# A change to a kernel

A Trainium2 kernel in Tile. Each change is traced through the code before it is run; then its result is given, and at the end why.

## The inputs

From the reference program:

~~~python
kernel_name = 'mk_seq_postln_d4_jaxref_r4_6b13e6'
~~~

The reference program's inputs, by name, type and shape:

~~~text
L0_attn_x: float32 [2, 1024, 1024]
L0_attn_Wqk_w: float32 [256, 1024]
L0_attn_Wqk_b: float32 [256]
L0_attn_Wv_w: float32 [128, 1024]
L0_attn_Wv_b: float32 [128]
L0_attn_Wo_w: float32 [1024, 128]
L0_attn_Wo_b: float32 [1024]
L0_ffn_up: float32 [16, 64, 256]
L0_ffn_down: float32 [16, 256, 64]
L0_ffn_perm: int32 [1024]
L1_attn_conv_w: float32 [3, 1024, 768]
L1_attn_conv_b: float32 [768]
L1_attn_wq: float32 [256, 16, 64]
L1_attn_bq: float32 [16, 64]
L1_attn_wk: float32 [256, 16, 64]
L1_attn_bk: float32 [16, 64]
L1_attn_wv: float32 [256, 16, 64]
L1_attn_bv: float32 [16, 64]
L1_attn_wo: float32 [16, 64, 256]
L1_attn_bo: float32 [256]
L1_attn_proj_w: float32 [256, 1024]
L1_attn_proj_b: float32 [1024]
L1_ffn_weight: float32 [1024, 1024]
L1_ffn_bias: float32 [1024]
L1_ffn_gate_w: float32 [8, 1024]
L1_ffn_in_channel_scale: float32 [8, 1024]
L1_ffn_out_channel_scale: float32 [8, 1024]
L2_attn_in_proj_w: float32 [1024, 4096]
L2_attn_conv_w: float32 [2048, 4]
L2_attn_conv_b: float32 [2048]
L2_attn_x_proj_w: float32 [96, 2048]
L2_attn_dt_proj_w: float32 [2048, 64]
L2_attn_dt_bias: float32 [2048]
L2_attn_A_log: float32 [2048, 16]
L2_attn_D_param: float32 [2048]
L2_attn_out_proj_w: float32 [1024, 2048]
L2_attn_dt_ln_w: float32 [64]
L2_attn_B_ln_w: float32 [16]
L2_attn_C_ln_w: float32 [16]
L2_ffn_w_packed: int32 [1024, 512]
L2_ffn_w_scales: float32 [1024, 8]
L2_ffn_perm: int32 [1024]
L2_ffn_bias: float32 [1024]
L3_attn_Wqkv: float32 [1024, 768]
L3_attn_bqkv: float32 [768]
L3_attn_Wo: float32 [256, 1024]
L3_attn_bo: float32 [1024]
L3_ffn_base_W: float32 [1024, 1024]
L3_ffn_base_b: float32 [1024]
L3_ffn_router_W: float32 [15, 1024]
L3_ffn_router_b: float32 [15]
L3_ffn_A: float32 [8, 16, 1024]
L3_ffn_B: float32 [8, 1024, 16]
L3_ffn_expert_map: int32 [15]
~~~

## The kernel

This version passes the check below. Parts that the changes do not touch are left out, as marked.

~~~python
import math
from contextlib import ExitStack
import concourse.bass as bass
import concourse.tile as tile
from concourse import mybir
from concourse.masks import make_identity
F = mybir.dt.float32
I = mybir.dt.int32
R = mybir.dt.float32r
AF = mybir.ActivationFunctionType
ALU = mybir.AluOpType
AX = mybir.AxisListType
PSUM = bass.MemoryType.PSUM
DRAM = bass.MemoryType.DRAM
P = 128
B = 2
S = 1024
D = 1024
NT = S // P
KD = D // P
HALF = 512
WB = 8
class Net:
    def __init__(self, ctx, tc, ins, out):
        self.tc, self.nc, self.i, self.out = tc, tc.nc, ins, out
        nc = self.nc
        self.const = ctx.enter_context(tc.tile_pool(name="const", bufs=1))
        self.wp = ctx.enter_context(tc.tile_pool(name="wp", bufs=WB))
        self.bp = ctx.enter_context(tc.tile_pool(name="bp", bufs=2))
        self.sp = ctx.enter_context(tc.tile_pool(name="sp", bufs=3))
        self.pp = ctx.enter_context(tc.tile_pool(name="pp", bufs=8, space=PSUM))
        self.dp = ctx.enter_context(tc.tile_pool(name="dp", bufs=1, space=DRAM))
# ... lines 33 to 35 left out
        self.x = c.tile([P, NT, D], F, name="x")
        self.xT = c.tile([P, KD, S + 2], F, name="xT")
        nc.gpsimd.memset(self.xT[:, :, 0:1], 0.0)
        nc.gpsimd.memset(self.xT[:, :, S + 1 : S + 2], 0.0)
        self.ident = c.tile([P, P], F, name="ident")
        make_identity(nc, self.ident)
        self.eps5 = c.tile([P, 1], F, name="eps5")
        nc.gpsimd.memset(self.eps5, 1e-5)
        self.eps6 = c.tile([P, 1], F, name="eps6")
        nc.gpsimd.memset(self.eps6, 1e-6)
        self.one = c.tile([P, 1], F, name="one")
        nc.gpsimd.memset(self.one, 1.0)
        self.sel = c.tile([P, 4, 32], F, name="sel")
        nc.sync.dma_start(self.sel, self.i["l2_sel"])
    def nm(self, s):
        self.count += 1
        return f"{s}_{self.count}"
    def ps(self):
        return self.pp.tile([P, HALF], F, tag="ps", name=self.nm("ps"))
    def small(self, shape, tag, dtype=F):
        return self.sp.tile(shape, dtype, tag=tag, name=self.nm(tag))
    def w(self, src=None, rows=P):
        t = self.wp.tile([P, 1024], F, tag="w", name=self.nm("w"))
        if src is not None:
            n = src.shape[-1]
            self.nc.sync.dma_start(t[:rows, :n], src)
        return t
    def param(self, pool, name, shape, dtype=F):
        t = pool.tile(shape, dtype, name=self.nm(name))
        self.nc.sync.dma_start(t, self.i[name])
        return t
    def row(self, name):
        t = self.bp.tile([P, D], F, tag="row", name=self.nm("row"))
        self.nc.sync.dma_start(t, self.i[name].partition_broadcast(P))
        return t
    def evac(self, out, in_):
        self.evacs += 1
        if self.evacs % 2:
            self.nc.vector.tensor_copy(out, in_)
        else:
            self.nc.scalar.copy(out, in_)
    def mm(self, out, pairs):
        n = len(pairs)
        for j, (lhsT, rhs) in enumerate(pairs):
            self.nc.tensor.matmul(out, lhsT, rhs, start=j == 0, stop=j == n - 1)
    def xcols(self, k, t0, n):
        return self.xT[:, k, 1 + t0 : 1 + t0 + n]
    def load_x(self, b):
        for tt in range(NT):
            self.nc.sync.dma_start(self.x[:, tt, :], self.i["x"][b, tt * P : (tt + 1) * P, :])
            self.to_xT(tt)
    def to_xT(self, tt):
        nc = self.nc
        for g in range(2):
            p = self.ps()
            for j in range(4):
                k = 4 * g + j
                nc.tensor.transpose(p[:, j * P : (j + 1) * P], self.x[:, tt, k * P : (k + 1) * P], self.ident)
            self.evac(
                self.xT[:, 4 * g : 4 * g + 4, 1 + tt * P : 1 + (tt + 1) * P],
                p.rearrange("p (k t) -> p k t", k=4),
            )
    def add_row(self, row):
        for tt in range(NT):
            self.nc.gpsimd.tensor_tensor(self.x[:, tt, :], self.x[:, tt, :], row, ALU.add)
    def add_x(self, tt, half, p):
        xs = self.x[:, tt, half * HALF : (half + 1) * HALF]
        self.nc.vector.tensor_tensor(xs, xs, p, ALU.add)
    def ln(self, tt):
        nc = self.nc
        st = self.small([P, 2, 6], "st")
        for h in range(2):
            nc.vector.bn_stats(st[:, h, :], self.x[:, tt, h * HALF : (h + 1) * HALF])
        mv = self.small([P, 2], "mv")
        nc.vector.bn_aggr(mv, st.rearrange("p a b -> p (a b)"))
        sd = self.small([P, 1], "sd")
        nc.scalar.activation(sd, mv[:, 1:2], AF.Sqrt, bias=self.eps5)
        rs = self.small([P, 1], "rs")
        nc.vector.reciprocal(rs, sd)
        nc.vector.tensor_scalar(self.x[:, tt, :], self.x[:, tt, :], mv[:, 0:1], rs, ALU.subtract, ALU.mult)
    def softmax_rows(self, t, shape, tag):
        nc = self.nc
        p, a, n = shape
        m = self.small([p, a], tag + "m")
        nc.vector.tensor_reduce(m, t, AX.X, ALU.max)
        nc.vector.tensor_tensor(t, t, m.unsqueeze(2).to_broadcast(shape), ALU.subtract)
        nc.scalar.activation(t, t, AF.Exp)
        s = self.small([p, a], tag + "s")
        nc.vector.tensor_reduce(s, t, AX.X, ALU.add)
        r = self.small([p, a], tag + "r")
        nc.vector.reciprocal(r, s)
        nc.vector.tensor_tensor(t, t, r.unsqueeze(2).to_broadcast(shape), ALU.mult)
    def l0_attn(self, b):
# ... lines 129 to 131 left out
        row = self.row("l0_bo")
        self.add_row(row)
        with self.tc.tile_pool(name=self.nm("l0a"), bufs=1) as lp, self.tc.tile_pool(name=self.nm("l0pt"), bufs=2) as ptp:
            bias = self.param(lp, "l0_bqkv", [P, 3])
            qT = lp.tile([P, 2, S], F, name=self.nm("qT"))
            kT = lp.tile([P, 2, S], F, name=self.nm("kT"))
            v = lp.tile([P, NT, 8, 32], F, name=self.nm("v"))
            ao = lp.tile([P, NT, P], F, name=self.nm("ao"))
# ... lines 140 to 143 left out
            nmax = [lp.tile([P, P], F, name=self.nm("nmax")) for _ in range(4)]
            for t in nmax:
                nc.gpsimd.memset(t, 0.0)
            for th in range(2):
                ts = slice(th * HALF, (th + 1) * HALF)
                for s, dst in ((0, qT), (1, kT), (2, v)):
# ... lines 150 to 153 left out
                    st = ptp.tile([P, HALF], F, tag="st", bufs=4, name=self.nm("st"))
# ... lines 155 to 166 left out
            for th in range(2):
# ... lines 168 to 191 left out
                for g in range(2):
                    po = self.ps()
                    for kt in range(NT):
# ... lines 195 to 204 left out
                        pt = ptp.tile([P, 4, HALF], F, tag="pt", bufs=3, name=self.nm("pt"))
# ... lines 206 to 215 left out
                    oT = ptp.tile([P, HALF], F, tag="oT", name=self.nm("oT"))
# ... lines 217 to 223 left out
                    on = ptp.tile([P, 16, 16], F, tag="on", name=self.nm("on"))
# ... lines 225 to 236 left out
                for tt in range(4 * th, 4 * th + 4):
                    p = self.ps()
                    nc.tensor.transpose(p[:, :P], ao[:, tt, :], self.ident)
                    aoT = ptp.tile([P, P], F, tag="aoT", name=self.nm("aoT"))
# ... lines 241 to 247 left out
    def l0_ffn(self, b):
# ... lines 249 to 251 left out
        xd = self.dp.tile([D, S], F, name=self.nm("xd"))
        yd = self.dp.tile([D, S], F, name=self.nm("yd"))
        with self.tc.tile_pool(name=self.nm("l0f"), bufs=1) as lp, self.tc.tile_pool(name=self.nm("l0g"), bufs=2) as gp:
# ... lines 255 to 257 left out
            for j in range(KD):
                t = lp.tile([P, S], F, tag="t", bufs=9, name=self.nm("t"))
# ... lines 260 to 262 left out
                o = gp.tile([P, S], F, tag="o", name=self.nm("o"))
                for th in range(2):
                    po = self.ps()
                    gl = gp.tile([P, 2, 2, HALF], F, tag="g", bufs=3, name=self.nm("g"))
# ... lines 267 to 297 left out
            for k in range(KD):
                t = lp.tile([P, S], F, tag="t", bufs=9, name=self.nm("t"))
# ... lines 300 to 311 left out
    def l1_attn(self, b):
        nc, i = self.nc, self.i
        row = self.row("l1_projb")
        self.add_row(row)
        with self.tc.tile_pool(name=self.nm("l1a"), bufs=1) as lp, self.tc.tile_pool(name=self.nm("l1s"), bufs=2) as spool:
# ... lines 317 to 320 left out
            mask = lp.tile([P, P], F, name=self.nm("mask"))
# ... lines 322 to 326 left out
            qkv = lp.tile([P, 6, S], F, name=self.nm("qkv"))
# ... lines 328 to 342 left out
            for th in range(2):
                ts = slice(th * HALF, (th + 1) * HALF)
                qh = lp.tile([P, 8, HALF], F, tag="qh", name=self.nm("qh"))
                kh = lp.tile([P, 8, HALF], F, tag="kh", name=self.nm("kh"))
                vh = lp.tile([P, 4, D], F, tag="vh", name=self.nm("vh"))
# ... lines 348 to 392 left out
                o2 = spool.tile([P, 2, HALF], F, tag="o2", bufs=1, name=self.nm("o2"))
# ... lines 394 to 417 left out
    def l1_softmax(self, p, mask, spool):
        nc = self.nc
        s = spool.tile([P, 4, P], F, tag="s", bufs=4, name=self.nm("s"))
# ... lines 421 to 423 left out
        nm = self.small([P, 4], "l1m")
        nc.vector.tensor_reduce(nm, s, AX.X, ALU.max, negate=True)
# ... lines 426 to 436 left out
        pt = spool.tile([P, HALF], F, tag="pt", bufs=4, name=self.nm("pt"))
        nc.vector.tensor_copy(pt, p)
        return pt
    def l1_ffn(self, b):
        nc, i = self.nc, self.i
        row = self.row("l1_fb")
        self.add_row(row)
        with self.tc.tile_pool(name=self.nm("l1f"), bufs=1) as lp, self.tc.tile_pool(name=self.nm("l1t"), bufs=2) as tp:
# ... lines 445 to 447 left out
            ws = lp.tile([P, KD, D], R, name=self.nm("ws"))
# ... lines 449 to 454 left out
            rt = lp.tile([P, NT, 8], F, name=self.nm("rt"))
            nc.vector.tensor_copy(rt, p[:, :64].rearrange("p (t e) -> p t e", e=8))
            self.softmax_rows(rt, [P, NT, 8], "l1f")
            rT = lp.tile([8, S], F, name=self.nm("rT"))
# ... lines 459 to 463 left out
            for th in range(2):
                hi = lp.tile([P, KD, HALF], R, tag="hi", name=self.nm("hi"))
                lo = lp.tile([P, KD, HALF], R, tag="lo", name=self.nm("lo"))
# ... lines 467 to 475 left out
                for q in range(4):
                    tt = 4 * th + q
                    for nh in range(2):
# ... lines 479 to 481 left out
                        os = tp.tile([P, HALF], F, tag="os", name=self.nm("os"))
                        nc.scalar.copy(os, p)
                        p = self.ps()
                        self.mm(
                            p, [(t[:, k, q * P : (q + 1) * P], ws[:, k, ns]) for k in range(KD) for t in (hi, lo)]
                        )
                        nc.vector.tensor_tensor(os, os, p, ALU.mult)
                        self.add_x(tt, nh, os)
                    self.ln(tt)
                    self.to_xT(tt)
    def l2_attn(self, b):
        nc, i = self.nc, self.i
        NCH, N, NR = 16, 16, 64
        NF = NR + 2 * N
        with (
            self.tc.tile_pool(name=self.nm("l2a"), bufs=1) as lp,
            self.tc.tile_pool(name=self.nm("l2q"), bufs=3) as qp,
            self.tc.tile_pool(name=self.nm("l2t"), bufs=2) as tp,
        ):
            cw = self.param(lp, "l2_convw", [P, NCH, 4])
            cb = self.param(lp, "l2_convb", [P, NCH])
            dtb = self.param(lp, "l2_dtb", [P, NCH])
            dpar = self.param(lp, "l2_D", [P, NCH])
            A = self.param(lp, "l2_Alog", [P, NCH * N])
            nc.scalar.activation(A, A, AF.Exp)
            nc.vector.tensor_scalar(A, A, -1.0, None, ALU.mult)
            lnw = lp.tile([P, NF], F, name=self.nm("lnw"))
            nc.sync.dma_start(lnw, i["l2_lnw"].partition_broadcast(P))
            wx = lp.tile([P, NCH * NF], F, name=self.nm("wx"))
            for j in range(2):
                nc.sync.dma_start(wx[:, j * 8 * NF : (j + 1) * 8 * NF], i["l2_xp"][j])
            wd = [self.w(i["l2_dtw"][j], NR) for j in range(2)]
            hist = lp.tile([P, NCH, 3], F, name=self.nm("hist"))
            nc.gpsimd.memset(hist, 0.0)
            hst = lp.tile([P, NCH * N], F, name=self.nm("hst"))
            def tmp(tag, bufs=2, n=HALF):
                return tp.tile([P, n], F, tag=tag, bufs=bufs, name=self.nm(tag))
            def dram(tag, n=HALF):
                return [self.dp.tile([P, n], F, name=self.nm(tag)) for _ in range(NCH)]
            xcd, szd, ddd, yd = [[dram(t, n) for _ in range(2)] for t, n in
                                 (("xcd", HALF), ("szd", HALF), ("ddd", 2 * HALF), ("yd", HALF))]
            px = {}
            def l2_in(u, c):
                u0 = u * HALF
                w = self.w(i["l2_in"][c])
                p = self.ps()
                self.mm(p, [(w[:, k * P : (k + 1) * P], self.xcols(k, u0, HALF)) for k in range(KD)])
                xp = tmp("xp", n=HALF + 3)
                nc.gpsimd.tensor_copy(xp[:, 0:3], hist[:, c, :])
                nc.scalar.copy(xp[:, 3:], p)
                nc.gpsimd.tensor_copy(hist[:, c, :], xp[:, HALF:])
                w = self.w(i["l2_in"][16 + c])
                p = self.ps()
                self.mm(p, [(w[:, k * P : (k + 1) * P], self.xcols(k, u0, HALF)) for k in range(KD)])
                acc = tmp("xo")
                nc.scalar.activation(acc, xp[:, 0:HALF], AF.Identity, scale=cw[:, c, 0:1], bias=cb[:, c : c + 1])
                for k in range(1, 4):
                    nc.vector.scalar_tensor_tensor(
                        acc, xp[:, k : k + HALF], cw[:, c, k : k + 1], acc, ALU.mult, ALU.add
                    )
                nc.scalar.activation(acc, acc, AF.Silu)
                nc.sync.dma_start(xcd[u][c][:], acc)
                sz = tmp("zo")
                nc.scalar.activation(sz, p, AF.Silu)
                nc.sync.dma_start(szd[u][c][:], sz)
                if c == 0:
                    px[u] = self.ps()
                nc.tensor.matmul(
                    px[u][:NF, :], wx[:, c * NF : (c + 1) * NF], acc, start=c == 0, stop=c == NCH - 1
                )
            def l2_norm(u):
                raw = tmp("xo")
                nc.scalar.copy(raw[:NF, :], px[u][:NF, :])
                p = self.ps()
                for tt in range(4):
                    nc.tensor.transpose(
                        p[:, tt * NF : (tt + 1) * NF], raw[:NF, tt * P : (tt + 1) * P], self.ident[:NF, :NF]
                    )
                pT = self.ps()
                pn = tmp("pn", 1, 4 * NF)
                nc.scalar.activation(pn, p[:, : 4 * NF], AF.Square)
                ss = self.small([P, 4, 3], "ss")
                parts = ((0, NR), (NR, N), (NR + N, N))
                pnv, pv = [t.rearrange("p (t f) -> p t f", f=NF) for t in (pn, p[:, : 4 * NF])]
                for j, (lo, n) in enumerate(parts):
                    nc.vector.tensor_reduce(ss[:, :, j], pnv[:, :, lo : lo + n], AX.X, ALU.add)
                nc.scalar.activation(ss[:, :, 0:1], ss[:, :, 0:1], AF.Sqrt, bias=self.eps6, scale=1.0 / NR)
                nc.scalar.activation(ss[:, :, 1:3], ss[:, :, 1:3], AF.Sqrt, bias=self.eps6, scale=1.0 / N)
                rr = self.small([P, 4, 3], "rr")
                nc.vector.reciprocal(rr, ss)
                for tt in range(4):
                    for j, (lo, n) in enumerate(parts):
                        nc.vector.scalar_tensor_tensor(
                            pnv[:, tt, lo : lo + n], pv[:, tt, lo : lo + n], rr[:, tt, j : j + 1],
                            lnw[:, lo : lo + n], ALU.mult, ALU.mult,
                        )
                    nc.tensor.transpose(pT[:NF, tt * P : (tt + 1) * P], pnv[:, tt, :], self.ident)
                dbc = tp.tile([NF, HALF], F, tag="dbc", bufs=1, name=self.nm("dbc"))
                nc.vector.tensor_copy(dbc, pT[:NF, :])
                bcd = self.dp.tile([2 * N, HALF], F, name=self.nm("bcd"))
                nc.sync.dma_start(bcd[:], dbc[NR:NF, :])
                br, cr = tmp("br", 1), tmp("cr", 1)
                for t, r0 in ((br, 0), (cr, N)):
                    nc.sync.dma_start(t, bcd[r0 : r0 + N, :].unsqueeze(1).to_broadcast([N, 8, HALF]))
                return dbc, br, cr
            def l2_dt(u, c, dbc):
                p = self.ps()
                nc.tensor.matmul(
                    p, wd[c // 8][:NR, (c % 8) * P : (c % 8 + 1) * P], dbc[0:NR, :], start=True, stop=True
                )
                xc = tmp("xi")
                nc.sync.dma_start(xc, xcd[u][c][:])
                e, one, lg = tmp("e", 1), tmp("one", 1), tmp("lg", 1)
                dd = tmp("dd", n=2 * HALF)
                dt, dtx = dd[:, 0:HALF], dd[:, HALF:]
                nc.scalar.activation(e, p, AF.Abs, bias=dtb[:, c : c + 1])
                nc.scalar.activation(e, e, AF.Exp, scale=-1.0)
                nc.vector.tensor_scalar(dt, p, dtb[:, c : c + 1], 0.0, ALU.add, ALU.max)
                nc.scalar.activation(one, e, AF.Identity, bias=self.one)
                nc.scalar.activation(lg, one, AF.Ln)
                nc.vector.scalar_tensor_tensor(e, one, 1.0, e, ALU.subtract, ALU.subtract)
                nc.gpsimd.tensor_tensor(lg, lg, e, ALU.subtract)
                nc.gpsimd.tensor_tensor(dt, dt, lg, ALU.add)
                nc.gpsimd.tensor_tensor(dtx, dt, xc, ALU.mult)
                nc.sync.dma_start(ddd[u][c][:], dd)
            def l2_scan(u, c, br, cr):
                xc, sz = tmp("xs"), tmp("zs")
                nc.sync.dma_start(xc, xcd[u][c][:])
                nc.sync.dma_start(sz, szd[u][c][:])
                py = self.ps()
                rows = ddd[u][c].rearrange("(j q d) t -> q d j t", j=4, q=4)
                for q in range(4):
                    dt = qp.tile([P, 4, HALF], F, tag="dt", bufs=2, name=self.nm("dt"))
                    h = qp.tile([P, 4, HALF], F, tag="h", name=self.nm("h"))
                    for t, t0 in ((dt, 0), (h, HALF)):
                        for j in range(4):
                            nc.sync.dma_start(
                                t[:, j], rows[q][:, j, t0 : t0 + HALF].unsqueeze(0).to_broadcast([N, 8, HALF])
                            )
                    nc.gpsimd.tensor_tensor(h, h, br.unsqueeze(1).to_broadcast([P, 4, HALF]), ALU.mult)
                    g0 = c * 16 + 4 * q
                    for j in range(4):
                        dA = self.ps()
                        nc.scalar.activation(dA, dt[:, j, :], AF.Exp, scale=A[:, g0 + j : g0 + j + 1])
                        nc.vector.tensor_tensor_scan(
                            h[:, j, :], dA, h[:, j, :], hst[:, g0 + j : g0 + j + 1] if u else 0.0, ALU.mult, ALU.add
                        )
                    if u == 0:
                        nc.scalar.copy(hst[:, g0 : g0 + 4], h[:, :, HALF - 1])
                    nc.vector.tensor_tensor(h, h, cr.unsqueeze(1).to_broadcast([P, 4, HALF]), ALU.mult)
                    for j in range(4):
                        r = slice(32 * j, 32 * j + 32)
                        nc.tensor.matmul(py[r, :], self.sel[:, q, :], h[:, j, :], start=q == 0, stop=q == 3)
                nc.vector.scalar_tensor_tensor(xc, xc, dpar[:, c : c + 1], py, ALU.mult, ALU.add)
                nc.vector.tensor_tensor(xc, xc, sz, ALU.mult)
                nc.sync.dma_start(yd[u][c][:], xc)
            def l2_out(u):
                for nh in range(2):
                    acc = [self.ps() for _ in range(4)]
                    for c2 in range(NCH // 2):
                        w = self.w(i["l2_out"][nh, c2])
                        y = self.w()
                        for cc in range(2):
                            nc.sync.dma_start(y[:, cc * HALF : (cc + 1) * HALF], yd[u][2 * c2 + cc][:])
                        for cc in range(2):
                            c = 2 * c2 + cc
                            for tt in range(4):
                                nc.tensor.matmul(
                                    acc[tt],
                                    y[:, cc * HALF + tt * P : cc * HALF + (tt + 1) * P],
                                    w[:, cc * HALF : (cc + 1) * HALF],
                                    start=c == 0,
                                    stop=c == NCH - 1,
                                )
                    for tt in range(4):
                        self.add_x(4 * u + tt, nh, acc[tt])
                for tt in range(4):
                    self.ln(4 * u + tt)
                    self.to_xT(4 * u + tt)
            for c in range(NCH):
                l2_in(0, c)
            nbc = l2_norm(0)
            for u in range(2):
                dbc, br, cr = nbc
                l2_dt(u, 0, dbc)
                for c in range(NCH):
                    if c < NCH - 1:
                        l2_dt(u, c + 1, dbc)
                    l2_scan(u, c, br, cr)
                    if u == 0:
                        l2_in(1, c)
                if u == 0:
                    nbc = l2_norm(1)
                l2_out(u)
    def l2_dequant(self):
        nc, i = self.nc, self.i
        self.wq = self.dp.tile([D, D], F, name="wq")
        with self.tc.tile_pool(name="deq", bufs=1) as lp:
            idx = self.param(lp, "l2_perm", [P, 4, 2], I)
            for c in range(4):
                sc = self.w()
                for g in range(2):
                    nc.sync.dma_start(
                        sc[64 * g : 64 * g + 64, :], i["l2_scales"][2 * c + g].partition_broadcast(64)
                    )
                pk = lp.tile([P, D], I, tag="pk", name=self.nm("pk"))
                nc.sync.dma_start(pk, i["l2_packed"][c * P : (c + 1) * P, :])
                for s in range(2):
                    q = lp.tile([P, D], I, tag="q", name=self.nm("q"))
                    if s == 0:
                        nc.vector.tensor_scalar(q, pk, 15, None, ALU.bitwise_and)
                    else:
                        nc.vector.tensor_scalar(q, pk, 4, 15, ALU.logical_shift_right, ALU.bitwise_and)
                    f = self.w()
                    nc.vector.scalar_tensor_tensor(f, q, 8.0, sc, ALU.subtract, ALU.mult)
                    nc.gpsimd.indirect_dma_start(
                        out=self.wq[:],
                        out_offset=bass.IndirectOffsetOnAxis(ap=idx[:, c, s : s + 1], axis=0),
                        in_=f,
                        in_offset=None,
                    )
    def l2_ffn(self, b):
        row = self.row("l2_fb")
        self.add_row(row)
        wt = [self.w(self.wq[k * P : (k + 1) * P, :]) for k in range(KD)]
        for tt in range(NT):
            for nh in range(2):
                p = self.ps()
                self.mm(p, [(self.xcols(k, tt * P, P), wt[k][:, nh * HALF : (nh + 1) * HALF]) for k in range(KD)])
                self.add_x(tt, nh, p)
            self.ln(tt)
            self.to_xT(tt)
    def l3_attn(self, b):
        nc, i = self.nc, self.i
        row = self.row("l3_bo")
        self.add_row(row)
        wt = [self.w(i["l3_wqkv"][k]) for k in range(KD)]
        with self.tc.tile_pool(name=self.nm("l3a"), bufs=1) as lp, self.tc.tile_pool(name=self.nm("l3p"), bufs=2) as tp:
            bqk = self.param(lp, "l3_bqk", [P, 4])
            bv = lp.tile([P, 256], F, name=self.nm("bv"))
            nc.sync.dma_start(bv, i["l3_bv"].partition_broadcast(P))
            qk = lp.tile([P, 4, S], F, name=self.nm("qk"))
            v = lp.tile([P, NT, 256], F, name=self.nm("v"))
# ... lines 725 to 738 left out
            for th in range(2):
                pt = lp.tile([P, NT, HALF], F, tag="pt", bufs=2, name=self.nm("pt"))
                rinv = lp.tile([P, 4], F, tag="rinv", bufs=2, name=self.nm("rinv"))
                for q in range(4):
# ... lines 743 to 756 left out
                    pr = tp.tile([P, S], F, tag="pr", name=self.nm("pr"))
# ... lines 758 to 772 left out
                oT = tp.tile([P, 2, HALF], F, tag="oT", bufs=1, name=self.nm("oT"))
# ... lines 774 to 789 left out
    def l3_ffn(self, b):
        nc, i = self.nc, self.i
        NR = 15
        row = self.row("l3_fb")
        self.add_row(row)
        with self.tc.tile_pool(name=self.nm("l3f"), bufs=1) as lp:
            rw = self.param(lp, "l3_rw", [P, KD, NR])
            rb = lp.tile([P, NR], F, name=self.nm("rb"))
            nc.sync.dma_start(rb, i["l3_rb"].partition_broadcast(P))
            mp = self.param(lp, "l3_map", [NR, 1], I)
            mf = lp.tile([NR, 1], F, name=self.nm("mf"))
            nc.vector.tensor_copy(mf, mp)
            ei = lp.tile([NR, 8, 16], I, name=self.nm("ei"))
            nc.gpsimd.iota(ei, pattern=[[1, 8], [0, 16]], base=0, channel_multiplier=0)
            oh = lp.tile([NR, P], F, name=self.nm("oh"))
            nc.vector.tensor_copy(oh, ei.rearrange("p a b -> p (a b)"))
            nc.vector.tensor_scalar(oh, oh, mf, None, ALU.is_equal)
            before = lp.tile([P, NR, NR], F, name=self.nm("before"))
# ... lines 808 to 815 left out
            pr = lp.tile([P, NT, NR], F, name=self.nm("pr"))
# ... lines 817 to 826 left out
            gt = lp.tile(sh, F, name=self.nm("gt"))
            eq = lp.tile(sh, F, name=self.nm("eq"))
# ... lines 829 to 833 left out
            rank = lp.tile([P, NT, NR], F, name=self.nm("rank"))
            nc.vector.tensor_reduce(rank, gt, AX.X, ALU.add)
            nc.vector.scalar_tensor_tensor(pr, rank, 7.5, pr, ALU.is_lt, ALU.mult)
            prT = lp.tile([NR, S], F, name=self.nm("prT"))
# ... lines 838 to 843 left out
            hT = lp.tile([P, S], F, name=self.nm("hT"))
# ... lines 845 to 854 left out
            for tt in range(NT):
# ... lines 856 to 865 left out
                nc.sync.dma_start(self.out[b, tt * P : (tt + 1) * P, :], self.x[:, tt, :])
def net_kernel(tc, ins, out):
    with ExitStack() as ctx:
        net = Net(ctx, tc, ins, out)
# ... lines 870 to 879 left out
def layouts(g):
    import numpy as np
    c = np.ascontiguousarray
    def rows(w, per):
        k, n = w.shape
        return c(w.reshape(k // (per * P), per, P, n).transpose(0, 2, 1, 3).reshape(-1, P, per * n))
    def cols(v):
        return c(v.reshape(-1, P).T)
    o = {"x": c(g("L0_attn_x"))}
    w = g("L0_attn_Wqk_w").reshape(P, 2, D)
    bias = g("L0_attn_Wqk_b").reshape(P, 2)
# ... lines 891 to 898 left out
    cw = g("L1_attn_conv_w").reshape(3, KD, P, 6, P)
# ... lines 900 to 911 left out
    o["l1_fb"] = c(g("L1_ffn_bias"))
    o["l1_gate"] = rows(g("L1_ffn_gate_w").T, 8)[0].reshape(P, KD, 8)
    o["l1_ics"] = c(g("L1_ffn_in_channel_scale"))
    o["l1_ocs"] = c(g("L1_ffn_out_channel_scale"))
    w = g("L2_attn_in_proj_w").reshape(KD, P, 32, P)
    o["l2_in"] = c(w.transpose(2, 1, 0, 3).reshape(32, P, 1024))
    o["l2_convw"] = c(g("L2_attn_conv_w").reshape(16, P, 4).transpose(1, 0, 2))
    o["l2_convb"] = cols(g("L2_attn_conv_b"))
    o["l2_xp"] = rows(g("L2_attn_x_proj_w").T, 8)
    o["l2_dtw"] = c(g("L2_attn_dt_proj_w").T.reshape(64, 2, 1024).transpose(1, 0, 2))
    o["l2_dtb"] = cols(g("L2_attn_dt_bias"))
    o["l2_Alog"] = c(g("L2_attn_A_log").reshape(16, 4, 4, 8, 16).transpose(4, 3, 0, 2, 1).reshape(P, 256))
    eye = np.eye(32, dtype=np.float32).reshape(4, 8, 32)
    o["l2_sel"] = c(np.tile(eye.transpose(1, 0, 2), (16, 1, 1)))
    o["l2_D"] = cols(g("L2_attn_D_param"))
    w = g("L2_attn_out_proj_w").T.reshape(8, 2, P, 2, HALF)
    o["l2_out"] = c(w.transpose(3, 0, 2, 1, 4).reshape(2, 8, P, 1024))
    o["l2_lnw"] = np.concatenate([g("L2_attn_dt_ln_w"), g("L2_attn_B_ln_w"), g("L2_attn_C_ln_w")])
    o["l2_packed"] = c(g("L2_ffn_w_packed").T)
    o["l2_scales"] = c(g("L2_ffn_w_scales").T)
    o["l2_perm"] = c(g("L2_ffn_perm").reshape(4, P, 2).transpose(1, 0, 2))
    o["l2_fb"] = c(g("L2_ffn_bias"))
    o["l3_wqkv"] = rows(g("L3_attn_Wqkv"), 1)
    o["l3_bqk"] = cols(g("L3_attn_bqkv")[:512])
    o["l3_bv"] = c(g("L3_attn_bqkv")[512:])
    o["l3_wo"] = rows(g("L3_attn_Wo"), 1)
    o["l3_bo"] = c(g("L3_attn_bo"))
    o["l3_fw"] = rows(g("L3_ffn_base_W").T, 1)
# ... lines 940 to 946 left out
def kernel(**inputs):
# ... lines 948 to 952 left out
    ins = {
        name: nc.dram_tensor(name, a.shape, mybir.dt.from_np(a.dtype), kind="ExternalInput").ap()
        for name, a in arrays.items()
    }
    out = nc.dram_tensor("out", (B, S, D), F, kind="ExternalOutput").ap()
# ... lines 958 to 962 left out
~~~

## The check

Each version is built for the chip and then run in the instruction-level simulator with its race detector on. The run must end, and the outputs must be finite and agree with the reference within bounds. A version can fail by a data race, a semaphore race, a deadlock, NaN or inf, wrong values, a read of memory that it has not written, or a refusal by the build. The simulator fills memory that was never written with NaN and refuses most reads of bytes that still belong to an earlier tile. Tile gives a tile its slot at its first write; tiles of one tag take their slots in the order in which the code first writes them, while other ready work may be reordered; a deadlock over slots is found when the kernel is built.

## Change 1, to the kernel above

~~~diff
--- before.py
+++ after.py
@@ -493,6 +493,7 @@
         nc, i = self.nc, self.i
         NCH, N, NR = 16, 16, 64
         NF = NR + 2 * N
+        SL = 8 * NCH
         with (
             self.tc.tile_pool(name=self.nm("l2a"), bufs=1) as lp,
             self.tc.tile_pool(name=self.nm("l2q"), bufs=3) as qp,
@@ -511,44 +512,57 @@
             for j in range(2):
                 nc.sync.dma_start(wx[:, j * 8 * NF : (j + 1) * 8 * NF], i["l2_xp"][j])
             wd = [self.w(i["l2_dtw"][j], NR) for j in range(2)]
+            w = self.w(i["l2_rep"])
+            rep = lp.tile([P, 8, P], R, name=self.nm("rep"))
+            nc.scalar.copy(rep.rearrange("p g n -> p (g n)"), w)
             hist = lp.tile([P, NCH, 3], F, name=self.nm("hist"))
             nc.gpsimd.memset(hist, 0.0)
             hst = lp.tile([P, NCH * N], F, name=self.nm("hst"))
             def tmp(tag, bufs=2, n=HALF):
                 return tp.tile([P, n], F, tag=tag, bufs=bufs, name=self.nm(tag))
-            def dram(tag, n=HALF):
-                return [self.dp.tile([P, n], F, name=self.nm(tag)) for _ in range(NCH)]
-            xcd, szd, ddd, yd = [[dram(t, n) for _ in range(2)] for t, n in
-                                 (("xcd", HALF), ("szd", HALF), ("ddd", 2 * HALF), ("yd", HALF))]
-            px = {}
-            def l2_in(u, c):
-                u0 = u * HALF
-                w = self.w(i["l2_in"][c])
-                p = self.ps()
-                self.mm(p, [(w[:, k * P : (k + 1) * P], self.xcols(k, u0, HALF)) for k in range(KD)])
+            def dram(tag, shape, dtype=F):
+                return [[self.dp.tile(shape, dtype, name=self.nm(tag)) for _ in range(NCH)] for _ in range(2)]
+            xcd, szd, yd = [dram(t, [P, HALF]) for t in ("xcd", "szd", "yd")]
+            dxd = dram("dxd", [32, 4, HALF])
+            hld = dram("hld", [P, 2, HALF])
+            px, norms, hl, hs, dA, py = {}, {}, {}, {}, {}, {}
+            late = {}
+            def at(k, f, *args):
+                late.setdefault(k, []).append((f, args))
+            def l2_x(u, c, p):
                 xp = tmp("xp", n=HALF + 3)
-                nc.gpsimd.tensor_copy(xp[:, 0:3], hist[:, c, :])
+                nc.scalar.copy(xp[:, 0:3], hist[:, c, :])
                 nc.scalar.copy(xp[:, 3:], p)
-                nc.gpsimd.tensor_copy(hist[:, c, :], xp[:, HALF:])
-                w = self.w(i["l2_in"][16 + c])
-                p = self.ps()
-                self.mm(p, [(w[:, k * P : (k + 1) * P], self.xcols(k, u0, HALF)) for k in range(KD)])
+                nc.scalar.copy(hist[:, c, :], xp[:, HALF:])
+                nc.scalar.activation(p, xp[:, 0:HALF], AF.Identity, scale=cw[:, c, 0:1], bias=cb[:, c : c + 1])
+                return xp
+            def l2_taps(c, p, xp):
+                for k in range(1, 4):
+                    nc.vector.scalar_tensor_tensor(p, xp[:, k : k + HALF], cw[:, c, k : k + 1], p, ALU.mult, ALU.add)
+            def l2_silu(u, c, p, zo):
                 acc = tmp("xo")
-                nc.scalar.activation(acc, xp[:, 0:HALF], AF.Identity, scale=cw[:, c, 0:1], bias=cb[:, c : c + 1])
-                for k in range(1, 4):
-                    nc.vector.scalar_tensor_tensor(
-                        acc, xp[:, k : k + HALF], cw[:, c, k : k + 1], acc, ALU.mult, ALU.add
-                    )
-                nc.scalar.activation(acc, acc, AF.Silu)
+                nc.scalar.activation(acc, p, AF.Silu)
+                nc.scalar.activation(zo, zo, AF.Silu)
                 nc.sync.dma_start(xcd[u][c][:], acc)
-                sz = tmp("zo")
-                nc.scalar.activation(sz, p, AF.Silu)
-                nc.sync.dma_start(szd[u][c][:], sz)
+                nc.sync.dma_start(szd[u][c][:], zo)
+                return acc
+            def l2_px(u, c, acc):
                 if c == 0:
                     px[u] = self.ps()
                 nc.tensor.matmul(
                     px[u][:NF, :], wx[:, c * NF : (c + 1) * NF], acc, start=c == 0, stop=c == NCH - 1
                 )
+            def l2_in(u, c):
+                u0 = u * HALF
+                pz, p = self.ps(), self.ps()
+                for t, m in ((pz, 16), (p, 0)):
+                    w = self.w(i["l2_in"][m + c])
+                    self.mm(t, [(w[:, k * P : (k + 1) * P], self.xcols(k, u0, HALF)) for k in range(KD)])
+                xp = l2_x(u, c, p)
+                zo = tmp("zo")
+                nc.scalar.copy(zo, pz)
+                l2_taps(c, p, xp)
+                l2_px(u, c, l2_silu(u, c, p, zo))
             def l2_norm(u):
                 raw = tmp("xo")
                 nc.scalar.copy(raw[:NF, :], px[u][:NF, :])
@@ -557,7 +571,6 @@
                     nc.tensor.transpose(
                         p[:, tt * NF : (tt + 1) * NF], raw[:NF, tt * P : (tt + 1) * P], self.ident[:NF, :NF]
                     )
-                pT = self.ps()
                 pn = tmp("pn", 1, 4 * NF)
                 nc.scalar.activation(pn, p[:, : 4 * NF], AF.Square)
                 ss = self.small([P, 4, 3], "ss")
@@ -567,6 +580,7 @@
                     nc.vector.tensor_reduce(ss[:, :, j], pnv[:, :, lo : lo + n], AX.X, ALU.add)
                 nc.scalar.activation(ss[:, :, 0:1], ss[:, :, 0:1], AF.Sqrt, bias=self.eps6, scale=1.0 / NR)
                 nc.scalar.activation(ss[:, :, 1:3], ss[:, :, 1:3], AF.Sqrt, bias=self.eps6, scale=1.0 / N)
+                nc.scalar.preload_act_table_set("natural_log_exp_and_others")
                 rr = self.small([P, 4, 3], "rr")
                 nc.vector.reciprocal(rr, ss)
                 for tt in range(4):
@@ -575,67 +589,249 @@
                             pnv[:, tt, lo : lo + n], pv[:, tt, lo : lo + n], rr[:, tt, j : j + 1],
                             lnw[:, lo : lo + n], ALU.mult, ALU.mult,
                         )
+                pT = self.ps()
+                for tt in range(4):
                     nc.tensor.transpose(pT[:NF, tt * P : (tt + 1) * P], pnv[:, tt, :], self.ident)
-                dbc = tp.tile([NF, HALF], F, tag="dbc", bufs=1, name=self.nm("dbc"))
-                nc.vector.tensor_copy(dbc, pT[:NF, :])
+                dbc = tp.tile([NF, HALF], F, tag="dbc", bufs=2, name=self.nm("dbc"))
+                nc.scalar.copy(dbc, pT[:NF, :])
                 bcd = self.dp.tile([2 * N, HALF], F, name=self.nm("bcd"))
                 nc.sync.dma_start(bcd[:], dbc[NR:NF, :])
-                br, cr = tmp("br", 1), tmp("cr", 1)
+                br, cr = tmp("br"), tmp("cr", 1)
                 for t, r0 in ((br, 0), (cr, N)):
                     nc.sync.dma_start(t, bcd[r0 : r0 + N, :].unsqueeze(1).to_broadcast([N, 8, HALF]))
-                return dbc, br, cr
-            def l2_dt(u, c, dbc):
+                norms[u] = [dbc, br, cr, None]
+            def l2_cr(u):
+                norms[u][3] = self.ps()
+                nc.scalar.copy(norms[u][3], norms[u][2])
+            def l2_dt(u, c, k):
                 p = self.ps()
                 nc.tensor.matmul(
-                    p, wd[c // 8][:NR, (c % 8) * P : (c % 8 + 1) * P], dbc[0:NR, :], start=True, stop=True
+                    p, wd[c // 8][:NR, (c % 8) * P : (c % 8 + 1) * P], norms[u][0][0:NR, :], start=True, stop=True
                 )
-                xc = tmp("xi")
+                xc = tmp("xi", 1)
                 nc.sync.dma_start(xc, xcd[u][c][:])
                 e, one, lg = tmp("e", 1), tmp("one", 1), tmp("lg", 1)
-                dd = tmp("dd", n=2 * HALF)
-                dt, dtx = dd[:, 0:HALF], dd[:, HALF:]
-                nc.scalar.activation(e, p, AF.Abs, bias=dtb[:, c : c + 1])
-                nc.scalar.activation(e, e, AF.Exp, scale=-1.0)
-                nc.vector.tensor_scalar(dt, p, dtb[:, c : c + 1], 0.0, ALU.add, ALU.max)
-                nc.scalar.activation(one, e, AF.Identity, bias=self.one)
-                nc.scalar.activation(lg, one, AF.Ln)
-                nc.vector.scalar_tensor_tensor(e, one, 1.0, e, ALU.subtract, ALU.subtract)
-                nc.gpsimd.tensor_tensor(lg, lg, e, ALU.subtract)
-                nc.gpsimd.tensor_tensor(dt, dt, lg, ALU.add)
-                nc.gpsimd.tensor_tensor(dtx, dt, xc, ALU.mult)
-                nc.sync.dma_start(ddd[u][c][:], dd)
-            def l2_scan(u, c, br, cr):
-                xc, sz = tmp("xs"), tmp("zs")
+                dt, dtx = lg, xc
+                hi = tp.tile([P, HALF], R, tag="hi", bufs=1, name=self.nm("hi"))
+                lo = tp.tile([P, HALF], R, tag="lo", bufs=1, name=self.nm("lo"))
+                def act1():
+                    nc.scalar.activation(e, p, AF.Abs, bias=dtb[:, c : c + 1])
+                    nc.scalar.activation(e, e, AF.Exp, scale=-1.0)
+                def act2():
+                    nc.vector.tensor_scalar(p, p, dtb[:, c : c + 1], 0.0, ALU.add, ALU.max)
+                    nc.scalar.activation(one, e, AF.Identity, bias=self.one)
+                    nc.scalar.activation(lg, one, AF.Ln)
+                def pool1():
+                    nc.gpsimd.tensor_scalar(one, one, 1.0, None, ALU.subtract)
+                    nc.gpsimd.tensor_tensor(e, e, one, ALU.subtract)
+                    nc.gpsimd.tensor_tensor(lg, lg, e, ALU.add)
+                def sum1():
+                    nc.vector.tensor_tensor(dt, lg, p, ALU.add)
+                def parts():
+                    nc.scalar.copy(hi, dt)
+                    nc.gpsimd.tensor_tensor(dtx, dt, xc, ALU.mult)
+                    for j in range(4):
+                        nc.sync.dma_start(dxd[u][c][:, j, :], dtx[32 * j : 32 * j + 32, :])
+                def low():
+                    nc.gpsimd.tensor_tensor(lo, dt, hi.bitcast(F), ALU.subtract)
+                    for s, t in ((0, hi), (1, lo)):
+                        nc.sync.dma_start(hld[u][c][:, s, :], t.bitcast(F))
+                def load():
+                    t = qp.tile([P, 2, HALF], F, tag="hl", bufs=2, name=self.nm("hl"))
+                    for s in range(2):
+                        nc.sync.dma_start(
+                            t[64 * s : 64 * s + 64], hld[u][c][:, s, :].rearrange("(a r) t -> r a t", a=2)
+                        )
+                    hl[u, c] = t
+                for n, f in enumerate((act1, act2, pool1, sum1, parts, low)):
+                    at(k + 1 + n, f)
+                at(k + 8, load)
+            def of(k):
+                return k // SL, k % SL // 8, k % 8 // 2, k % 2
+            def rows(k):
+                u, c, q, jj = of(k)
+                h = qp.tile([P, 2, HALF], F, tag="h", bufs=9, name=self.nm("h"))
+                src = dxd[u][c][8 * q : 8 * q + 8, 2 * jj : 2 * jj + 2, :].rearrange("d j t -> d (j t)")
+                nc.sync.dma_start(
+                    h.rearrange("p j t -> p (j t)"), src.unsqueeze(0).to_broadcast([N, 8, 2 * HALF])
+                )
+                hs[k] = h
+            def times_b(k):
+                nc.gpsimd.tensor_tensor(
+                    hs[k], hs[k], norms[of(k)[0]][1].unsqueeze(1).to_broadcast([P, 2, HALF]), ALU.mult
+                )
+            def decay(k, m):
+                u, c, q, jj = of(k)
+                dA[k, m] = self.ps()
+                nc.tensor.matmul(dA[k, m], rep[:, 4 * m + q, :], hl[u, c][:, jj, :].bitcast(R), start=True, stop=True)
+                g = 16 * c + 4 * q + 2 * jj + m
+                nc.scalar.activation(dA[k, m], dA[k, m], AF.Exp, scale=A[:, g : g + 1])
+            def scan(k, m):
+                u, c, q, jj = of(k)
+                g = 16 * c + 4 * q + 2 * jj + m
+                nc.vector.tensor_tensor_scan(
+                    hs[k][:, m, :], dA.pop((k, m)), hs[k][:, m, :], hst[:, g : g + 1] if u else 0.0, ALU.mult, ALU.add
+                )
+            def keep(k):
+                u, c, q, jj = of(k)
+                if u == 0:
+                    g = 16 * c + 4 * q + 2 * jj
+                    nc.scalar.copy(hst[:, g : g + 2], hs[k][:, :, HALF - 1])
+            def times_c(k):
+                nc.vector.tensor_tensor(
+                    hs[k], hs[k], norms[of(k)[0]][3].unsqueeze(1).to_broadcast([P, 2, HALF]), ALU.mult
+                )
+            def states(k):
+                u, c, q, _ = of(k)
+                if q == 0:
+                    py[u, c] = self.ps()
+                for j in range(4):
+                    nc.tensor.matmul(
+                        py[u, c][32 * j : 32 * j + 32, :], self.sel[:, q, :], hs[k - 1 + j // 2][:, j % 2, :],
+                        start=q == 0, stop=q == 3,
+                    )
+            def y_in(k):
+                u, c = k // SL, k % SL // 8
+                xc, sz = tmp("xs", 1), tmp("zs", 1)
                 nc.sync.dma_start(xc, xcd[u][c][:])
                 nc.sync.dma_start(sz, szd[u][c][:])
-                py = self.ps()
-                rows = ddd[u][c].rearrange("(j q d) t -> q d j t", j=4, q=4)
-                for q in range(4):
-                    dt = qp.tile([P, 4, HALF], F, tag="dt", bufs=2, name=self.nm("dt"))
-                    h = qp.tile([P, 4, HALF], F, tag="h", name=self.nm("h"))
-                    for t, t0 in ((dt, 0), (h, HALF)):
-                        for j in range(4):
-                            nc.sync.dma_start(
-                                t[:, j], rows[q][:, j, t0 : t0 + HALF].unsqueeze(0).to_broadcast([N, 8, HALF])
-                            )
-                    nc.gpsimd.tensor_tensor(h, h, br.unsqueeze(1).to_broadcast([P, 4, HALF]), ALU.mult)
-                    g0 = c * 16 + 4 * q
-                    for j in range(4):
-                        dA = self.ps()
-                        nc.scalar.activation(dA, dt[:, j, :], AF.Exp, scale=A[:, g0 + j : g0 + j + 1])
-                        nc.vector.tensor_tensor_scan(
-                            h[:, j, :], dA, h[:, j, :], hst[:, g0 + j : g0 + j + 1] if u else 0.0, ALU.mult, ALU.add
+                return xc, sz
+            def y_out(k, xc, sz):
+                u, c = k // SL, k % SL // 8
+                p = py.pop((u, c))
+                nc.vector.scalar_tensor_tensor(p, xc, dpar[:, c : c + 1], p, ALU.mult, ALU.add)
+                nc.vector.tensor_tensor(sz, sz, p, ALU.mult)
+                nc.sync.dma_start(yd[u][c][:], sz)
+            def ins(u, k0):
+                def one(u, c):
+                    u0 = u * HALF
+                    w = {}
+                    def load():
+                        for m in (16, 0):
+                            w[m] = self.w(i["l2_in"][m + c])
+                    def call(m, k, now):
+                        if k == 0:
+                            w[m, 0] = self.ps()
+                        p = w[m, 0]
+                        nc.tensor.matmul(
+                            p, w[m][:, k * P : (k + 1) * P], self.xcols(k, u0, HALF), start=k == 0, stop=k == KD - 1
                         )
-                    if u == 0:
-                        nc.scalar.copy(hst[:, g0 : g0 + 4], h[:, :, HALF - 1])
-                    nc.vector.tensor_tensor(h, h, cr.unsqueeze(1).to_broadcast([P, 4, HALF]), ALU.mult)
-                    for j in range(4):
-                        r = slice(32 * j, 32 * j + 32)
-                        nc.tensor.matmul(py[r, :], self.sel[:, q, :], h[:, j, :], start=q == 0, stop=q == 3)
-                nc.vector.scalar_tensor_tensor(xc, xc, dpar[:, c : c + 1], py, ALU.mult, ALU.add)
-                nc.vector.tensor_tensor(xc, xc, sz, ALU.mult)
-                nc.sync.dma_start(yd[u][c][:], xc)
-            def l2_out(u):
+                        if k == KD - 1 and m:
+                            def z():
+                                w["z"] = tmp("zo")
+                                nc.scalar.copy(w["z"], p)
+                            at(now + 1, z)
+                        elif k == KD - 1:
+                            def x():
+                                w["x"] = l2_x(u, c, p)
+                            at(now + 1, x)
+                            at(now + 2, lambda: l2_taps(c, p, w["x"]))
+                            def s():
+                                w["s"] = l2_silu(u, c, p, w["z"])
+                                nc.scalar.preload_act_table_set("natural_log_exp_and_others")
+                            at(now + 3, s)
+                            at(now + 5, lambda: l2_px(u, c, w["s"]))
+                            if c == NCH - 1:
+                                at(now + 6, l2_norm, u)
+                    return load, [(call, m, k) for m in (16, 0) for k in range(KD)]
+                return [one(u, c) for c in range(NCH)]
+            def outs(u):
+                w = {}
+                def load(nh, pr, c2):
+                    wt = self.w(i["l2_out"][nh, c2])
+                    y = self.w()[:, :HALF].rearrange("p (c t) -> p c t", c=2)
+                    for cc in range(2):
+                        nc.sync.dma_start(y[:, cc, :], yd[u][2 * c2 + cc][:, pr * 2 * P : (pr + 1) * 2 * P])
+                    w["w", nh, pr, c2] = wt, y
+                def call(nh, pr, c2, cc, t, now):
+                    if c2 == 0 and cc == 0:
+                        w[nh, pr, t] = self.ps()
+                    p = w[nh, pr, t]
+                    wt, y = w["w", nh, pr, c2]
+                    last = c2 == NCH // 2 - 1 and cc == 1
+                    nc.tensor.matmul(
+                        p, y[:, cc, t * P : (t + 1) * P], wt[:, cc * HALF : (cc + 1) * HALF],
+                        start=c2 == 0 and cc == 0, stop=last,
+                    )
+                    if last:
+                        at(now + 1, self.add_x, 4 * u + 2 * pr + t, nh, p)
+                gap = [(None,)] * 6
+                return [
+                    (
+                        lambda v=(nh, pr, c2): load(*v),
+                        gap * (c2 == 0) + [(call, nh, pr, c2, cc, t) for cc in range(2) for t in range(2)],
+                    )
+                    for pr in range(2) for nh in range(2) for c2 in range(NCH // 2)
+                ]
+            for c in range(NCH):
+                l2_in(0, c)
+            BEFORE = 16
+            with self.tc.manual_schedule():
+                fill = []
+                for n, (load, calls) in enumerate(ins(1, 0)):
+                    fill.append((load, calls))
+                todo, ahead = [], []
+                def take(units, lead):
+                    for n, (load, calls) in enumerate(units):
+                        ahead.append((len(todo) - lead, load))
+                        todo.extend(calls)
+                take(fill, 20)
+                taken = 0
+                l2_norm(0)
+                for k in range(-BEFORE, 2 * SL + 6):
+                    if -BEFORE <= k < 2 * SL - 16 and k % 8 == 0:
+                        l2_dt((k + 16) // SL, (k + 16) % SL // 8, k)
+                    if k == SL + 12:
+                        take(outs(0), 8)
+                    if k == -1 or k == SL:
+                        l2_cr(max(k, 0) // SL)
+                    n = 4 if k < -1 else 2
+                    batch = []
+                    for _ in range(n):
+                        while ahead and ahead[0][0] <= taken:
+                            ahead.pop(0)[1]()
+                        if taken < len(todo):
+                            batch.append(todo[taken])
+                            taken += 1
+                    def pe(last=False):
+                        while batch and (last or len(batch) > n - 1):
+                            f, *args = batch.pop(0)
+                            if f:
+                                f(*args, k)
+                    live = 0 <= k < 2 * SL
+                    if 0 <= k + 6 < 2 * SL:
+                        rows(k + 6)
+                    if 0 <= k + 2 < 2 * SL:
+                        times_b(k + 2)
+                    if 0 <= k - 1 < 2 * SL:
+                        keep(k - 1)
+                    pe()
+                    for m in range(2):
+                        if live:
+                            scan(k, m)
+                        if 0 <= k + 1 < 2 * SL:
+                            decay(k + 1, m)
+                        if m:
+                            break
+                        if k % 2 == 1 and 0 <= k - 2 < 2 * SL:
+                            states(k - 2)
+                        for f, args in late.pop(k, []):
+                            f(*args)
+                        pe(True)
+                    if 0 <= k - 1 < 2 * SL:
+                        times_c(k - 1)
+                    if live and k % 8 == 4:
+                        v = y_in(k)
+                        at(k + 5, lambda k=k, v=v: y_out(k, *v))
+                while late:
+                    for f, args in late.pop(min(late)):
+                        f(*args)
+            def tail(u, first):
+                if first:
+                    for tt in range(4):
+                        self.ln(4 * u + tt)
+                        self.to_xT(4 * u + tt)
+                    return
                 for nh in range(2):
                     acc = [self.ps() for _ in range(4)]
                     for c2 in range(NCH // 2):
@@ -658,21 +854,8 @@
                 for tt in range(4):
                     self.ln(4 * u + tt)
                     self.to_xT(4 * u + tt)
-            for c in range(NCH):
-                l2_in(0, c)
-            nbc = l2_norm(0)
-            for u in range(2):
-                dbc, br, cr = nbc
-                l2_dt(u, 0, dbc)
-                for c in range(NCH):
-                    if c < NCH - 1:
-                        l2_dt(u, c + 1, dbc)
-                    l2_scan(u, c, br, cr)
-                    if u == 0:
-                        l2_in(1, c)
-                if u == 0:
-                    nbc = l2_norm(1)
-                l2_out(u)
+            tail(0, True)
+            tail(1, False)
     def l2_dequant(self):
         nc, i = self.nc, self.i
         self.wq = self.dp.tile([D, D], F, name="wq")
@@ -922,6 +1105,7 @@
     o["l2_dtb"] = cols(g("L2_attn_dt_bias"))
     o["l2_Alog"] = c(g("L2_attn_A_log").reshape(16, 4, 4, 8, 16).transpose(4, 3, 0, 2, 1).reshape(P, 256))
     eye = np.eye(32, dtype=np.float32).reshape(4, 8, 32)
+    o["l2_rep"] = c(np.tile(np.eye(64, dtype=np.float32).reshape(64, 8, 1, 8).repeat(16, 2).reshape(64, 1024), (2, 1)))
     o["l2_sel"] = c(np.tile(eye.transpose(1, 0, 2), (16, 1, 1)))
     o["l2_D"] = cols(g("L2_attn_D_param"))
     w = g("L2_attn_out_proj_w").T.reshape(8, 2, P, 2, HALF)
~~~

### Trace

1. The diff in order.
- `SL = 8 * NCH` = 128.
- New `rep` [128,8,128] in R, copied from a `w` tile of `l2_rep`.
- DRAM: `ddd` is replaced by `dxd` [32,4,512] and `hld` [128,2,512].
- `l2_in` is split; its taps now work in PSUM and `zo` comes from a copy.
- `l2_norm`: `pT` is allocated later, `dbc` and `br` get 2 slots, a table preload is added.
- `l2_dt` is staged through `late`, with `xi` at one slot and new tags `hi`, `lo`, `hl`.
- The scan becomes `rows`, `times_b`, `decay`, `scan`, `keep`, `times_c`, `states`, with `h` [128,2,512] in 9 slots.
- `ins`, `outs` and a loop from k=-16 to 261 run inside `manual_schedule`; then `tail`. `layouts` gains `l2_rep`.

2. Do the new indices preserve channels? `l2_rep` has row r equal to one at group g, column n*8+d, when r = 8g+d. `decay` uses g = 4m+q, so r = 32m+8q+d. `load` puts channel 64a+r at slice a, and jj picks a. The channel is 32(2jj+m)+8q+d, which `rows` also gives through `dxd[8q:8q+8, 2jj:2jj+2]`. The A column 16c+4q+2jj+m matches the (c,q,j) layout. Hi occupies partitions 0–63 and lo 64–127, and the tiled identity sums them. Consistent.

3. Is the softplus unchanged? The old code formed (one-1)-e and subtracted it from lg. `pool1` forms e-(one-1) and adds it. `sum1` adds the max term from p. Same value.

4. Operand legality. The GpSimd operations touch `one`, `e`, `lg`, `dt`, `xc`, `hi`, `lo`, `h` and `br`, all SBUF. The vector operations in `l2_taps`, `act2`, `sum1`, `y_out`, `times_c` and `scan` have one PSUM tensor input each, and PSUM writes are fp32. The Trainium skill's PSUM page allows one PSUM tensor input per VectorE instruction. `hl` is a float tile bitcast to R for the matmul; its bytes came from `hi` and `lo`, written as R. The Trainium skill does not say whether a builder follows that origin through DRAM, so some risk remains.

5. Producers before readers, channel c. `l2_dt` at 8c-16, `parts` at 8c-11, `low` at 8c-10, `load` at 8c-8. `rows(8c)` is at 8c-6 and `decay(8c)` at 8c-1. `l2_dt(1,0)` runs at k=112. The last `ins` call index is 255: 60 calls precede k=-1, then two per trip, so it falls at k=96. `l2_px` is at 101 and `l2_norm(1)` at 102, before 112. `l2_cr(1)` at 128 precedes `times_c(128)` at 129. The last `y_out` of u=0 is at 129, and `outs(0)` starts loading at 140. Every name exists in time.

6. State carry. At trip k, `keep(k-1)` reads column 511 before `times_c(k-1)` multiplies it, and `states(k-2)` comes a trip after `times_c(k-2)`. The `hst` columns written at u=0 are read 128 trips later. Safe.

7. PSUM, 8 slots, middle trip. Live are `cr`, `px`, `py`, two `dA`, one `l2_dt` p and two `ins` tiles: eight. At k≡0 mod 8 the new p is the eighth. At k≡3 `py` starts as the eighth, its predecessor having ended at k≡1. `ins`: pz runs from k≡1 to its copy at 5, the next p starts at 5, the old p ends at 3, so two remain. During the four-call trips three `ins` tiles can live, but `cr`, `dA` and `py` are absent. At 102 the last `ins` tile is gone, so `l2_norm(1)` fits. At 128 two `cr`, `py`, two `dA` and one p make six. Fits.

8. Tag `w`, 8 slots. `wd` holds 2. `ins` with lead 20 peaks at 5 more. `outs` with lead 8 holds three units, 6 tiles, giving exactly 8. The thresholds are even, so each load is written after the calls that free the oldest unit. `outs` takes 152 calls from k=140 and ends near 215. Fits.

9. Tag `h`, 9 slots. At k=3, `rows(9)` is the tenth tile; tiles 0–8 are live because `states(1)`, the last reader of 0 and 1, is written later in the same trip. Does this form a cycle? `rows(9)` is a DMA on the sync queue. `states(1)` sits on TensorE and needs `times_c(1)` from k=2 plus earlier TensorE work, none of which needs a sync DMA written after `rows(9)`. With order kept per engine, TensorE proceeds and frees tiles 0 and 1. Under a strict global order it would be a build deadlock. The printed lines do not show which order `manual_schedule` imposes. At later odd k the shape is the same; at even k nine suffice.

10. Other tags. `hl`: the load at 8c-8 follows the last `decay` of channel c-2, so two slots do. `xi`, `e`, `one`, `lg`, `hi`, `lo` finish by stage k+6 and are reused at k+8. `xs`, `zs` span k≡4 to 1. `cr` is read into PSUM at -1, before its rewrite at 102.

11. SBUF bytes. Constants about 66700, `wp` 32768, `bp` 8192; `lp` 13312 with `rep`; `qp` 8192+36864 = 45056; `tp` 4120+4096+4096+1536+4096+4096+9*2048 = 40472. Sum about 206500 of about 212800, leaving about 6300 for the small `sp` tags. The old `lp`+`qp`+`tp` total was 2048 bytes lower. It fits if the `sp` tags in left-out code stay small.

12. Closures: `gap` entries unpack to f=None and are skipped; `z`, `x`, `s` bind each unit's own `w` and `p`; `late` is drained after the loop. `tail(0, True)` normalises after all `add_x` of u=0, and `ins(1)` has already read `xT`.

13. Weighing. No index, producer or operand fault is found, and the PSUM and `w` counts fit exactly. The riskiest new access is the tenth `h` tile at `rows(9)`; `states(1)` on another engine, independent of that DMA, closes it unless the manual order is global, in which case the build would report a deadlock. The R bitcast of `hl` is the next risk. The forecast is a pass with real doubt.

Verdict before the run: it passes the check (chance of passing: 62 in 100).

### Result

The version passed the check. It also gave the right result on a Trainium2 chip.

## Why change 1 passed

A near version deadlocked:

~~~text
DeadlockException: Deadlock detected!
Tile row_3196_13277 (needed by I-13278, InstDMACopy from kernel.py::69) is waiting for a slot of tag 'row' of pool 'bp' (bufs=2); all of that tag's slots are held by row_2952_12185, row_3025_12547.
Tile e_2162_8698 (needed by I-8720, InstActivation from kernel.py::618) is waiting for a slot of tag 'e' of pool 'l2t_1250' (bufs=1); all of that tag's slots are held by e_2153_8681.
Tile xi_2161_8696 (needed by I-8697, InstDMACopy from kernel.py::612) is waiting for a slot of tag 'xi' of pool 'l2t_1250' (bufs=1); all of that tag's slots are held by xi_2152_8679.
[cut]
~~~

From that version to this one:

~~~diff
--- before.py
+++ after.py
@@ -734,6 +734,4 @@
                             if c == NCH - 1:
                                 at(now + 6, l2_norm, u)
-                                for c1 in range(2):
-                                    at(now + 8 + 8 * c1, l2_dt, u, c1, now + 8 + 8 * c1)
                     return load, [(call, m, k) for m in (16, 0) for k in range(KD)]
                 return [one(u, c) for c in range(NCH)]
@@ -781,8 +779,7 @@
                 taken = 0
                 l2_norm(0)
-                l2_dt(0, 0, -BEFORE)
                 for k in range(-BEFORE, 2 * SL + 6):
-                    if k == -BEFORE + 8:
-                        l2_dt(0, 1, k)
+                    if -BEFORE <= k < 2 * SL - 16 and k % 8 == 0:
+                        l2_dt((k + 16) // SL, (k + 16) % SL // 8, k)
                     if k == SL + 12:
                         take(outs(0), 8)
@@ -827,8 +824,4 @@
                         v = y_in(k)
                         at(k + 5, lambda k=k, v=v: y_out(k, *v))
-                    if live and k % 8 == 0:
-                        c = k % SL // 8
-                        if c < NCH - 2:
-                            l2_dt(k // SL, c + 2, k)
                 while late:
                     for f, args in late.pop(min(late)):
~~~

The risk is the one-slot tags `xi`, `e`, `one`, `lg`, `hi` and `lo`: two `l2_dt` calls must never overlap. The line `if -BEFORE <= k < 2 * SL - 16 and k % 8 == 0:` starts exactly one call per eight trips. Its last compute stage, `low`, is at k+6 and the next call is at k+8.

The near version started `l2_dt` from four places, and two of them meet in one trip. The last `ins` call falls at k=96, so `at(now + 8 + 8 * c1, l2_dt, ...)` starts channel (1,0) at 104. The live branch starts channel (0,15), c=13 plus 2, in the same trip. Both `act1` stages then land at 105. The second writes `e` while the first tile still needs `act2` at 106 and `pool1` at 107. `act2` stands behind the blocked activation on ScalarE, and `pool1` needs its result, so the slot is never freed.

The message fits: `e_2162_8698` waits, in an InstActivation, for `e_2153_8681`, and `xi_2161_8696` for `xi_2152_8679`. That these are channels (0,15) and (1,0) is likely, since the message prints no trip. The waiting `row` tile is likely a consequence. The rule, slots freed only after the last reader, while the order on an engine under `manual_schedule` follows the code, rests on the code and the message.

The trace in hindsight. The forecast was right. Step 10 decided it: "finish by stage k+6 and are reused at k+8" closes the tags on which the near version deadlocked, and step 5 supplies the trips 96 and 112. Step 13 ranked the tenth `h` tile above them.

Step 7 is false in "At k≡0 mod 8 the new p is the eighth". There `pz` was already copied at 5, so the live tiles are `cr`, `px`, `py`, two `dA`, one `ins` tile and p: seven. The eighth comes at k≡1; the limit still holds. Step 6 is one trip off in "read 128 trips later": `keep(k-1)` writes its `hst` columns at trip k, and the scan of the other half reads them at trip k+127, so the distance is 127 trips and the order is still safe.

The result settles the doubts in steps 4 and 9: the bitcast of `hl` is accepted, and the order imposed does not deadlock on `rows(9)`. Step 11 rested on unprinted `sp` tags; the build found space.

To carry over. When a hand-ordered pipeline spreads one helper over later trips with one-slot tags, list every place that starts the helper with its actual trip number, above all where one half hands over to the next. Check that the previous use's last reader is written before the next first write.
